# A change to a kernel

A Trainium2 kernel in raw Bass. Each change is traced through the code before it is run; then its result is given, and at the end why.

## The inputs

The reference program's inputs, by name, type and shape:

~~~text
x: float32 [6250, 256]
src: int32 [100000]
dst: int32 [100000]
L0_gnn_W: float32 [8, 256, 32]
L0_gnn_a_src: float32 [8, 32, 1]
L0_gnn_a_dst: float32 [8, 32, 1]
L0_ffn_gate_w: float32 [256, 16]
L0_ffn_gate_b: float32 [16]
L0_ffn_w1: float32 [16, 256, 512]
L0_ffn_b1: float32 [16, 512]
L0_ffn_w2: float32 [16, 512, 256]
L0_ffn_b2: float32 [16, 256]
L0_ffn_gamma: float32 [256]
L0_ffn_beta: float32 [256]
~~~

## The kernel

This version passes the check below. Parts that the changes do not touch are left out, as marked.

~~~python
from contextlib import ExitStack
import concourse.bass as bass
from concourse import mybir
from concourse.alu_op_type import AluOpType as ALU
ACT = mybir.ActivationFunctionType
AXIS_FREE = mybir.AxisListType.X
F32 = mybir.dt.float32
I32 = mybir.dt.int32
U32 = mybir.dt.uint32
P = 128
NODES = 6250
EDGES = 100000
HEADS, F_IN, F_OUT = 8, 256, 32
EXPERTS, HIDDEN, TOP_K = 16, 512, 2
LN_EPS = 1e-5
SUM_EPS = 1e-10
SLOPE = 0.2
FAR_BELOW = -1e30
EXP_TOP = 80.0
TILES = -(-NODES // P)
LAST_ROWS = NODES - (TILES - 1) * P
CHUNKS = -(-EDGES // P)
GROUP = 8
GROUPS = -(-(CHUNKS + TILES - 1) // GROUP)
STEPS = GROUPS * GROUP
STEP_BLOCKS = -(-STEPS // P)
ROW = F_IN + HEADS
AD = HEADS + 1
BATCH = 7
BATCHES = TILES // BATCH
SLOT_TILES = (NODES * TOP_K + EXPERTS * (P - 1)) // P
BLOCKS = EXPERTS * TILES
NO_ROW = 1 << 20
KC = F_IN // P
FC = HIDDEN // P
assert TILES % BATCH == 0 and SLOT_TILES <= P and ROW <= 512
class Marks:
    def __init__(self):
        self.at = {}
    def put(self, name, sem, value):
        assert name not in self.at, name
        self.at[name] = (sem, value)
class Queue:
    def __init__(self, marks, sem):
        self.marks, self.sem, self.count, self.items = marks, sem, 0, []
    def do(self, emit, name=None):
        if name is not None:
            self.count += 1
            self.marks.put(name, self.sem, self.count)
        self.items.append(("do", emit, self.sem if name is not None else None))
    def dma(self, emit, counter, name):
        counter[1] += 16
        if name is not None:
            self.marks.put(name, counter[0], counter[1])
        self.items.append(("dma", emit, counter[0]))
    def wait(self, *names):
        for name in names:
            self.items.append(("wait", name, None))
    def emit(self, eng):
        passed = {}
        for kind, what, sem in self.items:
            if kind == "wait":
                s, value = self.marks.at[what]
                if passed.get(s.name, 0) < value:
                    eng.wait_ge(s, value)
                    passed[s.name] = value
            else:
                ins = what(eng)
                if sem is not None:
                    ins.then_inc(sem, 16 if kind == "dma" else 1)
def build_program(nc, x, src, dst, w_gnn, a_src, a_dst, gate_w, gate_b, w1, b1, w2, b2, gamma, beta, out):
    ctx = ExitStack()
    with ctx:
        ctx.enter_context(nc.allow_non_contiguous_dma(reason="one dst per chunk, few and small"))
        def sb(name, shape, dt=F32):
            return ctx.enter_context(nc.sbuf_tensor(name, shape, dt))
        def dram(name, shape, dt=F32):
            return nc.dram_tensor(name, shape, dt, kind="Internal").ap()
        def sem(name):
            return ctx.enter_context(nc.semaphore(name))
        def counter(name):
            return [sem(name), 0]
        node_rows = dram("node_rows", [TILES * P, ROW])
        x_plus_xn = dram("x_plus_xn", [TILES * P, F_IN])
        x1_rows = dram("x1_rows", [TILES * P, F_IN])
        y0_rows = dram("y0_rows", [TILES * P, F_IN])
        choice_rows = dram("choice_rows", [TILES * P * TOP_K, F_IN])
        src_pad = dram("src_pad", [CHUNKS * P], I32)
        dst_pad = dram("dst_pad", [CHUNKS * P], I32)
        slot_table = dram("slot_table", [(BLOCKS + 1) * P, 1], I32)
        region0 = sb("region0", [P, EXPERTS * KC * HIDDEN])
        region1 = sb("region1", [P, EXPERTS * FC * F_IN])
# ... lines 93 to 98 left out
        acc_t = acc.rearrange("p (t c) -> p t c", c=ROW)
        over_chunks = region1[:, 0:10 * CHUNKS].rearrange("p (n c) -> p n c", c=CHUNKS)
        first_bc, delta_bc, iota_chunk, junk = [over_chunks[:, n, :] for n in range(4)]
        row_a, row_b, row_c, row_d = [over_chunks[0:1, n, :] for n in range(4, 8)]
        ends_i = over_chunks[0:1, 8:10, :].bitcast(I32)
        blank = region1[0:BLOCKS // BATCH, 10 * CHUNKS:10 * CHUNKS + BATCH * P].bitcast(I32)
        behind = TILES * ROW
        def next_behind(parts, width):
            nonlocal behind
            behind += width
            return region1[0:parts, behind - width:behind]
        rows_at = 3072 + 8 * ROW
        rows_i = region2[:, rows_at:rows_at + 2 * STEP_BLOCKS * P].rearrange("p (s m) -> p s m", m=P).bitcast(I32)
        rows_f = next_behind(P, 4 * P).rearrange("p (s m) -> p s m", m=P)
        w_cat = next_behind(P, KC * (ROW + HEADS)).rearrange("p (c m) -> p c m", c=KC)
# ... lines 114 to 124 left out
        logits, top_v, top_i, base = [
            region3[:, sum(cut[:n + 1]):sum(cut[:n + 2])].rearrange("p (t e) -> p t e", e=e)
            for n, e in enumerate((EXPERTS, 8, 8, EXPERTS))]
        top_i = top_i.bitcast(U32)
        iota_row_i = sb("iota_row_i", [P, P], I32)
# ... lines 130 to 133 left out
        before = sb("before", [P, P])
        ones = sb("ones", [P, P])
        kcol_i = sb("kcol_i", [P, STEP_BLOCKS], I32)
        kcol = sb("kcol", [P, STEP_BLOCKS])
        step_c = sb("step_c", [P, STEP_BLOCKS])
        step_ci = sb("step_ci", [P, STEP_BLOCKS], U32)
        step_d = sb("step_d", [P, STEP_BLOCKS])
        step_t = sb("step_t", [P, STEP_BLOCKS])
        step_t128 = sb("step_t128", [P, STEP_BLOCKS])
        step_tc = sb("step_tc", [P, STEP_BLOCKS])
        tile_row = sb("tile_row", [1, STEP_BLOCKS * P], I32)
        tfirst = sb("tfirst", [1, GROUPS])
        tile_base = sb("tile_base", [P, TILES, AD])
# ... lines 147 to 195 left out
        bank = [ctx.enter_context(nc.psum_tensor(f"bank{i}", [P, 512], F32)) for i in range(8)]
        marks = Marks()
        V = Queue(marks, sem("vector_done"))
        S = Queue(marks, sem("scalar_done"))
        T = Queue(marks, sem("tensor_done"))
        G = Queue(marks, sem("pool_done"))
        D = Queue(marks, sem("sync_done"))
        def copy_s(out_, in_):
            return lambda e: e.activation(out_, in_, ACT.Copy)
        ld = {n: counter(f"ld_{n}") for n in ("dstcopy", "srccopy", "ends", "wg", "gate", "b1")}
        D.dma(lambda e: e.dma_start(dst_pad[0:EDGES].rearrange("(a b) -> a b", a=16),
# ... lines 207 to 209 left out
        D.dma(lambda e: e.dma_start(ends_i[:, 0, :], dst.rearrange("(a n) -> a n", a=1)[:, 0:EDGES:P]),
              ld["ends"], None)
        D.dma(lambda e: e.dma_start(ends_i[:, 1, 0:CHUNKS - 1],
                                    dst.rearrange("(a n) -> a n", a=1)[:, P - 1:EDGES:P]), ld["ends"], None)
        D.dma(lambda e: e.dma_start(ends_i[:, 1, CHUNKS - 1:CHUNKS],
                                    dst.rearrange("(a n) -> a n", a=1)[:, EDGES - 1:EDGES]), ld["ends"], "ends")
        for c in range(KC):
            D.dma(lambda e, c=c: e.dma_start(w_cat[:, c, 0:F_IN].rearrange("p (h o) -> p h o", o=F_OUT),
                                             w_gnn[:, c * P:(c + 1) * P, :].rearrange("h p o -> p h o")),
                  ld["wg"], None)
        for n, a in enumerate((a_src, a_dst)):
            D.dma(lambda e, n=n, a=a: e.dma_start(
                a_bc[:, n, :], a.rearrange("h o x -> (x h o)").partition_broadcast(P)), ld["wg"], "wg" if n == 1 else None)
# ... lines 223 to 229 left out
                x[r0:r0 + full * P, :].rearrange("(t p) f -> p t f", p=P)), xl[q],
                ("x", q) if full == BATCH else None)
        D.wait("x_tail")
        D.dma(lambda e: e.dma_start(x_all[0:LAST_ROWS, TILES - 1, :], x[(TILES - 1) * P:NODES, :]),
              xl[BATCHES - 1], ("x", BATCHES - 1))
        G.do(lambda e: e.memset(pad_i[:, 0:P], 0), None)
        G.do(lambda e: e.memset(pad_i[:, P:2 * P], -1), "pad")
        G.do(lambda e: e.iota(iota_row_i[:, :], [[1, P]], base=0, channel_multiplier=0))
        G.do(lambda e: e.iota(iota_col_i[:, :], [[0, 1]], base=0, channel_multiplier=1))
        G.do(lambda e: e.iota(kcol_i[:, :], [[P, STEP_BLOCKS]], base=0, channel_multiplier=1))
        G.do(lambda e: e.iota(junk.bitcast(I32), [[1, CHUNKS]], base=0, channel_multiplier=0), "iotas")
        G.do(lambda e: e.memset(blank[:, :], NO_ROW), "blank")
        G.do(lambda e: e.iota(dest_i[:, :, :], [[2 * P, TILES], [1, TOP_K]], base=0, channel_multiplier=2),
             "dest")
        S.wait("pad")
        tail = CHUNKS * P - EDGES
        S.dma(lambda e: e.dma_start(src_pad[EDGES:].rearrange("(a n) -> a n", a=1), pad_i[:, 0:tail]),
              ld["srccopy"], "src_pad")
        S.dma(lambda e: e.dma_start(dst_pad[EDGES:].rearrange("(a n) -> a n", a=1), pad_i[:, P:P + tail]),
              ld["dstcopy"], "dst_pad")
        S.dma(lambda e: e.dma_start(gate_sb[:, :, :], gate_w.rearrange("(c p) e -> p c e", p=P)),
              ld["gate"], None)
        S.dma(lambda e: e.dma_start(gate_b_bc[:, :], gate_b.partition_broadcast(P)), ld["gate"], "gate")
        S.dma(lambda e: e.dma_start(b1_rows[:, :], b1), ld["b1"], None)
        S.dma(lambda e: e.dma_start(gamma_bc[:, :], gamma.partition_broadcast(P)), ld["b1"], None)
        S.dma(lambda e: e.dma_start(beta_bc[:, :], beta.partition_broadcast(P)), ld["b1"], "b1")
        tb = counter("blank_dma")
        S.wait("blank")
        S.dma(lambda e: e.dma_start(
            slot_table[0:BLOCKS * P, :].rearrange("(p n) o -> p (n o)", n=BATCH * P), blank[:, :]), tb, None)
        S.dma(lambda e: e.dma_start(
            slot_table[BLOCKS * P:, :].rearrange("(a n) o -> a (n o)", a=1), blank[0:1, 0:P]), tb, "table0")
        V.wait("iotas")
        V.do(lambda e: e.tensor_copy(iota_row[:, :], iota_row_i[:, :]))
        V.do(lambda e: e.tensor_copy(iota_col[:, :], iota_col_i[:, :]))
        V.do(lambda e: e.tensor_copy(kcol[:, :], kcol_i[:, :]))
        V.do(lambda e: e.tensor_copy(iota_chunk, junk.bitcast(I32)), "iota_f")
        V.wait("iota_f")
        V.do(lambda e: e.tensor_scalar(ident[:, :], iota_row[:, :], iota_col[:, :], None, ALU.is_equal))
        V.do(lambda e: e.tensor_scalar(before[:, :], iota_row[:, :], iota_col[:, :], None, ALU.is_gt))
        V.do(lambda e: e.memset(ones[:, :], 1.0), "consts")
        V.do(lambda e: e.tensor_scalar(row_ok[:, :], iota_col[:, :], float(LAST_ROWS), None, ALU.is_lt))
        V.do(lambda e: e.memset(tile_base[:, :, HEADS:AD], 1.0))
        V.do(lambda e: e.memset(neg_max[:, 0:1], -FAR_BELOW))
        V.do(lambda e: e.memset(run_max[:, 0:1], FAR_BELOW), "inits")
        V.wait("ends")
        V.do(lambda e: e.tensor_scalar(ends_i[:, :, :], ends_i[:, :, :], 7, None, ALU.arith_shift_right), "t0")
        V.wait("t0")
        V.do(lambda e: e.tensor_copy(row_a[:, :], ends_i[:, 0, :]))
        V.do(lambda e: e.tensor_copy(row_b[:, :], ends_i[:, 1, :]))
        V.do(lambda e: e.memset(row_d[:, :], 1.0), "t1")
        V.wait("t1")
        V.do(lambda e: e.scalar_tensor_tensor(row_b[:, :], row_b[:, :], 1.0, row_a[:, :], ALU.add,
                                              ALU.subtract), "t2")
        V.wait("t2")
        V.do(lambda e: e.tensor_tensor_scan(row_c[:, :], row_d[:, :], row_b[:, :], 0.0, ALU.mult, ALU.add),
             "t3")
        V.wait("t3")
        V.do(lambda e: e.tensor_tensor(row_c[:, :], row_c[:, :], row_b[:, :], ALU.subtract), "t4")
        V.wait("t4")
        V.do(lambda e: e.tensor_tensor(row_d[:, :], row_a[:, :], row_c[:, :], ALU.subtract), "t5")
        T.wait("consts", "t5")
        for n, row in enumerate((row_c, row_d)):
            for b in range(2):
                lo, hi = b * 512, min(CHUNKS, b * 512 + 512)
                T.do(lambda e, n=n, b=b, row=row, lo=lo, hi=hi: e.matmul(
                    bank[4 + 2 * n + b][:, 0:hi - lo], ones[0:1, :], row[:, lo:hi], start=True, stop=True),
                    ("chunk_bc", n, b))
        for n, to in enumerate((first_bc, delta_bc)):
            for b in range(2):
                lo, hi = b * 512, min(CHUNKS, b * 512 + 512)
                S.wait(("chunk_bc", n, b))
                S.do(copy_s(to[:, lo:hi], bank[4 + 2 * n + b][:, 0:hi - lo]), ("chunk_sb", n, b))
        def step_tables():
            V.wait(("chunk_sb", 1, 1))
            for b in range(STEP_BLOCKS):
                V.do(lambda e, b=b: e.tensor_scalar(junk, first_bc, kcol[:, b:b + 1], 0.0, ALU.is_le, ALU.add,
                                                    accum_out=step_c[:, b:b + 1]), ("count", b))
                V.wait(("count", b))
                yield
            V.do(lambda e: e.tensor_scalar(step_c[:, :], step_c[:, :], -1.0, None, ALU.add), "step_c")
            V.wait("step_c")
            V.do(lambda e: e.tensor_copy(step_ci[:, :], step_c[:, :]), "step_ci")
            for b in range(STEP_BLOCKS):
                V.do(lambda e, b=b: e.scalar_tensor_tensor(junk, iota_chunk, step_c[:, b:b + 1], delta_bc,
                                                           ALU.is_equal, ALU.mult,
                                                           accum_out=step_d[:, b:b + 1]), ("delta", b))
                V.wait(("delta", b))
                yield
            V.do(lambda e: e.tensor_tensor(step_t[:, :], step_d[:, :], kcol[:, :], ALU.add), "step_t")
            V.wait("step_t")
            V.do(lambda e: e.tensor_scalar(step_t128[:, :], step_t[:, :], float(P), None, ALU.mult))
            V.do(lambda e: e.tensor_scalar(step_tc[:, :], step_t[:, :], float(TILES - 1), None, ALU.min), "step_tc")
            T.wait("step_tc", ("chunk_sb", 1, 1))
            for n, col in enumerate((step_tc, step_t)):
                for b in range(STEP_BLOCKS):
                    T.do(lambda e, n=n, b=b, col=col: e.transpose(
                        bank[4 + 2 * n + b // 4][0:1, (b % 4) * P:(b % 4 + 1) * P], col[:, b:b + 1], ident[:, :]),
                        ("tile_tr", n, b))
            V.wait(("tile_tr", 0, STEP_BLOCKS - 1))
            V.do(lambda e: e.tensor_copy(tile_row[:, 0:512], bank[4][0:1, :]))
            V.do(lambda e: e.tensor_copy(tile_row[:, 512:STEP_BLOCKS * P], bank[5][0:1, 0:STEP_BLOCKS * P - 512]),
                 "tile_row")
            V.wait(("tile_tr", 1, STEP_BLOCKS - 1))
            half = 512 // GROUP
            V.do(lambda e: e.tensor_copy(tfirst[:, 0:half], bank[6][0:1, 0:512:GROUP]))
            V.do(lambda e: e.tensor_copy(tfirst[:, half:GROUPS], bank[7][0:1, 0:(GROUPS - half) * GROUP:GROUP]),
                 "tfirst")
            yield
            rows_d = [[counter(f"rows_dma{b}_{n}") for n in range(2)] for b in range(STEP_BLOCKS)]
            def fetch(b):
                if b == 0:
                    G.wait("step_ci", "src_pad", "dst_pad")
                for n, table in enumerate((src_pad, dst_pad)):
                    G.dma(lambda e, n=n, table=table: e.indirect_dma_start(
                        rows_i[:, 2 * b + n, :], None, table.rearrange("(c e) -> c e", e=P),
                        bass.IndirectOffsetOnAxis(step_ci[:, b:b + 1], 0)), rows_d[b][n], ("rows", b, n))
            for b in range(4):
                fetch(b)
                yield
            for b in range(STEP_BLOCKS):
                for n in range(2):
                    slot = 2 * (b % 2) + n
                    V.wait(("rows", b, n))
                    if b >= 2:
                        V.wait(("rows_tr", b - 2, n))
                    if n == 0:
                        V.do(lambda e, slot=slot, b=b, n=n: e.tensor_copy(rows_f[:, slot, :], rows_i[:, 2 * b + n, :]),
                             ("rows_f", b, n))
                    else:
                        V.do(lambda e, slot=slot, b=b, n=n: e.tensor_scalar(
                            rows_f[:, slot, :], rows_i[:, 2 * b + n, :], step_t128[:, b:b + 1], None, ALU.subtract),
                            ("rows_f", b, n))
                    T.wait(("rows_f", b, n))
                    if b >= 2:
                        T.wait(("rows_sb", b - 2, n))
                    elif b == 0:
                        T.wait("tfirst")
                    T.do(lambda e, slot=slot: e.transpose(bank[4 + slot][:, 0:P], rows_f[:, slot, :],
                                                          ident[:, :]), ("rows_tr", b, n))
                    w = min(P, STEPS - b * P)
                    to = (src_idx, dloc)[n][:, b * P:b * P + w]
                    S.wait(("rows_tr", b, n))
                    S.do(copy_s(to, bank[4 + slot][:, 0:w]), ("rows_sb", b, n))
                if b + 4 < STEP_BLOCKS:
                    fetch(b + 4)
                yield
        tmp_a = region2[:, 7 * 1024:7 * 1024 + F_IN]
        for c in range(KC):
            for n in range(2):
                V.wait("wg")
                V.do(lambda e, c=c, n=n: e.tensor_tensor(tmp_a, w_cat[:, c, 0:F_IN], a_bc[:, n, :], ALU.mult),
                     ("wa", c, n))
                V.wait(("wa", c, n))
                V.do(lambda e, c=c, n=n: e.tensor_reduce(
                    w_cat[:, c, F_IN + HEADS * n:F_IN + HEADS * (n + 1)],
                    tmp_a.rearrange("p (h o) -> p h o", o=F_OUT), AXIS_FREE, ALU.add), ("w_cat", c, n))
                V.wait(("w_cat", c, n))
        xn_buf = region2[:, 0:1024].rearrange("p (s f) -> p s f", f=F_IN)
        xt_buf = region2[:, 1024:2048].rearrange("p (s f) -> p s f", f=F_IN)
        s_buf = region2[:, 2048:3072].rearrange("p (s f) -> p s f", f=F_IN)
        h_buf = region2[:, 3072:3072 + 8 * ROW].rearrange("p (s c) -> p s c", c=ROW)
        h_out = [counter(f"h_out{i}") for i in range(2)]
        s_out = [counter(f"s_out{i}") for i in range(4)]
        def var_plus_eps(tag, t0, n):
            V.wait((tag, "aggr", t0 + n - 1))
            V.do(lambda e: e.tensor_scalar(var_eps[:, t0:t0 + n], mean_var[:, t0:t0 + n, 1], LN_EPS, None,
                                           ALU.add), (tag, "var_eps", t0))
        def root(tag, t0, n):
            S.wait((tag, "var_eps", t0))
            S.do(lambda e: e.activation(std[:, t0:t0 + n], var_eps[:, t0:t0 + n], ACT.Sqrt), (tag, "std", t0))
        def var_std(tag, t0, n):
            var_plus_eps(tag, t0, n)
            root(tag, t0, n)
        def inv_std(tag, t0, n, rstd=rstd):
            V.wait((tag, "std", t0))
            V.do(lambda e: e.reciprocal(rstd[:, t0:t0 + n], std[:, t0:t0 + n]), (tag, "rstd", t0))
        def many_stats(tag, t0, tile_ap):
            for t in range(t0, t0 + BATCH + 1):
                if t < t0 + BATCH:
                    V.do(lambda e, t=t: e.bn_stats(stats[:, t % BATCH, :], tile_ap(t)), (tag, "stats", t))
                if t > t0:
                    V.wait((tag, "stats", t - 1))
                    V.do(lambda e, t=t: e.bn_aggr(mean_var[:, t - 1, :], stats[:, (t - 1) % BATCH, :]),
                         (tag, "aggr", t - 1))
        H_GROUP = 4
        def a_stats(q):
            V.wait(("x", q))
            many_stats("A", q * BATCH, lambda t: x_all[:, t, :])
            var_std("A", q * BATCH, BATCH)
# ... lines 420 to 424 left out
        for t in range(TILES):
            q, s4 = t // BATCH, t % 4
            next(tables, None)
            if t > TILES // 2 and t % 3 == 0 and blanked < TILES:
                n = min(7, TILES - blanked)
                if blanked == 0:
                    G.wait(("delta", STEP_BLOCKS - 1), "tfirst", "table0")
                G.do(lambda e, lo=blanked * ROW, hi=(blanked + n) * ROW: e.memset(acc[:, lo:hi], 0.0),
                     ("acc0", blanked))
                blanked += n
# ... lines 435 to 441 left out
            V.do(lambda e, t=t, s4=s4: e.tensor_scalar(
                xn_buf[:, s4, :], x_all[:, t, :], mean_var[:, t, 0:1], rstd[:, t:t + 1], ALU.subtract,
                ALU.mult), ("A_xn", t))
            G.wait(("A_xn", t))
            if t >= 4:
# ... lines 447 to 488 left out
        assert blanked == TILES and next(tables, "end") == "end"
        marks.put("acc0", *marks.at[("acc0", TILES - 7)])
        H_OUTS = (TILES - 1) // H_GROUP + 1
        T.wait("b1", ("A_h", TILES - 1), ("A_ad", TILES - 1))
# ... lines 493 to 502 left out
        SLOTS = len(gathered)
        row_in = [counter(f"row_in{i}") for i in range(SLOTS)]
        for g in range(GROUPS):
            if g == 0:
                for i in (H_OUTS - 2, H_OUTS - 1):
                    G.wait(("h_out", i))
                G.wait(("rows_sb", STEP_BLOCKS - 1, 0))
                for t in range(TILES - 4, TILES):
                    G.wait(("s_out", t))
# ... lines 512 to 522 left out
        TR_BANKS, Z_BANKS, M_BANK, AGG_BANKS = (0, 1), (2, 3), 4, (5, 6, 7)
        def b_onehot(g, js):
            if g >= GROUPS:
                return
            if g == 0:
                V.wait(("rows_sb", STEP_BLOCKS - 1, 1))
            if g >= 3:
                V.wait(("agg", g - 3, GROUP - 1))
            for j in js:
                k = g * GROUP + j
                V.do(lambda e, g=g, j=j, k=k: e.tensor_scalar(
                    onehot[:, (g % 3) * GROUP + j, :], iota_row[:, :], dloc[:, k:k + 1], None, ALU.is_equal),
                    ("onehot", g, j) if j % 4 == 3 else None)
        def b_transposes(g, halves=(0, 1)):
# ... lines 537 to 550 left out
        def b_attn_dst(g):
# ... lines 552 to 556 left out
            def emit(e, g=g):
                _, tiles = nc.values_load_multi_w_load_instructions(
                    tile_row[0:1, g * GROUP:(g + 1) * GROUP], engines=[mybir.EngineType.PE], min_val=0,
                    max_val=TILES - 1, skip_runtime_bounds_check_because="the value was clamped on chip")
                flat = tile_base[:, :, :].rearrange("p t c -> p (t c)")
                for j in range(GROUP):
                    ins = e.matmul(bank[Z_BANKS[g % 2]][:, j * AD:(j + 1) * AD], onehot_t[:, j, :],
                                   flat[:, bass.ds(tiles[j] * AD, AD)], start=True, stop=True)
                return ins
            T.do(emit, ("ad_mm", g))
            S.wait(("ad_mm", g))
# ... lines 568 to 573 left out
        def b_logits(g):
# ... lines 575 to 582 left out
            V.wait(("z_add", g))
            V.do(lambda e: e.scalar_tensor_tensor(zg, zg, SLOPE, zg, ALU.mult, ALU.max), ("z_relu", g))
            b_onehot(g + 1, (1,))
            V.wait(("z_relu", g), ("cap", g))
            V.do(lambda e: e.tensor_tensor(zg, zg, cap[:, g % 2, :].unsqueeze(2).broadcast_to(
                [P, GROUP, HEADS]), ALU.min), ("z_cap", g))
            b_onehot(g + 1, (2,))
            V.wait(("z_cap", g))
            if g >= 2:
                V.wait(("max_tr", g - 2))
            V.do(lambda e: e.tensor_reduce(zmax[:, g % 2:g % 2 + 1], zg.rearrange("p j h -> p (j h)"),
                                           AXIS_FREE, ALU.max), ("zmax", g))
            b_onehot(g + 1, (3,))
        def b_max_tr(g):
            T.wait(("zmax", g))
            if g >= 1:
                T.wait(("gmax", g - 1))
            T.do(lambda e: e.transpose(bank[M_BANK][0:1, 0:P], zmax[:, g % 2:g % 2 + 1], ident[:, :]),
                 ("max_tr", g))
        def b_max(g):
            V.wait(("max_tr", g))
            V.do(lambda e: e.tensor_reduce(gmax[:, g % 2:g % 2 + 1], bank[M_BANK][0:1, 0:P], AXIS_FREE,
                                           ALU.max), ("gmax", g))
            V.wait(("gmax", g))
            V.do(lambda e: e.tensor_tensor(run_max[:, g + 1:g + 2], run_max[:, g:g + 1],
                                           gmax[:, g % 2:g % 2 + 1], ALU.max), ("run_max", g))
        def b_max_bc(g):
            T.wait(("run_max", g))
            if g >= 1:
                T.wait(("neg_max", g - 1))
            T.do(lambda e: e.matmul(bank[M_BANK][:, P + 8:P + 9], ones[0:1, :], run_max[:, g + 1:g + 2],
                                    start=True, stop=True), ("max_bc", g))
        def b_exp(g):
            S.wait(("max_bc", g))
            S.do(lambda e: e.activation(neg_max[:, g + 1:g + 2], bank[M_BANK][:, P + 8:P + 9], ACT.Copy,
                                        scale=-1.0), ("neg_max", g))
            S.wait(("neg_max", g), ("z_cap", g))
            S.do(lambda e: e.activation(gathered[g % SLOTS][:, :, F_IN:ROW], z[:, g % 2, :, :], ACT.Exp,
                                        bias=neg_max[:, g + 1:g + 2]), ("p", g))
            S.do(lambda e: e.activation(fall[:, g:g + 1], neg_max[:, g:g + 1], ACT.Exp, scale=-1.0,
                                        bias=neg_max[:, g + 1:g + 2]), ("fall", g))
        def b_weigh(g, quarter):
            V.wait(("p", g))
            js = slice(quarter * 2, quarter * 2 + 2)
            hv = gathered[g % SLOTS][:, js, 0:F_IN].rearrange("p j (h o) -> p j h o", o=F_OUT)
            pv = gathered[g % SLOTS][:, js, F_IN:ROW].unsqueeze(3).broadcast_to([P, 2, HEADS, F_OUT])
            V.do(lambda e: e.tensor_tensor(hv, hv, pv, ALU.mult), ("weigh", g, quarter))
        def b_aggregate(g, js):
            for j in js:
                k = g * GROUP + j
                T.wait(("weigh", g, j // 2))
                if k >= 3:
                    T.wait(("add", (k - 3) // GROUP, (k - 3) % GROUP))
                T.do(lambda e, g=g, j=j, k=k: e.matmul(
                    bank[AGG_BANKS[k % 3]][:, 0:ROW], onehot[:, (g % 3) * GROUP + j, :],
                    gathered[g % SLOTS][:, j, :], start=True, stop=True), ("agg", g, j))
        add_tiles = {}
        def b_add_tiles(g):
            def load(e):
                _, add_tiles[g] = nc.values_load_multi_w_load_instructions(
                    tile_row[0:1, g * GROUP:(g + 1) * GROUP], engines=[mybir.EngineType.DVE], min_val=0,
                    max_val=TILES - 1, skip_runtime_bounds_check_because="the value was clamped on chip")
            if g == 0:
                V.wait("acc0", "tile_row")
            V.do(load)
        def b_add(g, j):
# ... lines 649 to 654 left out
            def emit(e):
                rows = acc[:, bass.ds(add_tiles[g][j] * ROW, ROW)]
                new = bank[AGG_BANKS[k % 3]][:, 0:ROW]
                if j == 0:
                    return e.scalar_tensor_tensor(rows, rows, fall[:, g:g + 1], new, ALU.mult, ALU.add)
                return e.tensor_tensor(rows, rows, new, ALU.add)
            V.do(emit, ("add", g, j))
        w1_ld = counter("ld_w1")
        def load_w1(part):
            e0, c = part // KC * 4, part % KC
            if part == 0:
                D.wait(("A_xn", TILES - 1), ("A_s", TILES - 1))
            D.dma(lambda e: e.dma_start(
                w1_sb.rearrange("p (x c f) -> p x c f", c=KC, f=HIDDEN)[:, e0:e0 + 4, c, :],
                w1[e0:e0 + 4, c * P:(c + 1) * P, :].rearrange("x p f -> p x f")), w1_ld,
                "w1" if e0 + 4 == EXPERTS and c == KC - 1 else None)
# ... lines 671 to 710 left out
        LAST = ("add", GROUPS - 1, GROUP - 1)
# ... lines 712 to 715 left out
        V.do(lambda e: e.tensor_scalar(late[:, :], bank[0][:, 0:GROUPS], iota_col[:, :], -FAR_BELOW,
                                       ALU.is_gt, ALU.mult), "late")
        V.wait("late")
        V.do(lambda e: e.tensor_tensor(late[:, :], late[:, :], neg_max[:, 1:GROUPS + 1], ALU.add), "late2")
        V.wait("late2")
        V.do(lambda e: e.tensor_reduce(late_min[:, :], late[:, :], AXIS_FREE, ALU.min), "late_min")
        V.wait("late_min")
        V.do(lambda e: e.tensor_scalar(late_min[:, :], late_min[:, :], neg_max[:, GROUPS:GROUPS + 1], EXP_TOP,
                                       ALU.subtract, ALU.min), "late3")
        S.wait("late3")
        S.do(lambda e: e.activation(late_min[:, :], late_min[:, :], ACT.Exp), "late4")
        T.wait("late4", "late")
        T.do(lambda e: e.transpose(bank[0][0:1, 0:P], late_min[:, :], ident[:, :]), "eps_tr")
        V.wait("eps_tr")
        V.do(lambda e: e.tensor_scalar(eps_row[:, :], bank[0][0:1, 0:P], SUM_EPS, None, ALU.mult), "eps_row")
        T.wait("eps_row")
        T.do(lambda e: e.matmul(bank[1][:, 0:TILES], ones[0:1, :], eps_row[:, 0:TILES], start=True, stop=True),
             "eps_bc")
        V.wait("eps_bc")
        V.do(lambda e: e.tensor_copy(eps_bc[:, :], bank[1][:, 0:TILES]), "eps")
        V.do(lambda e: e.tensor_scalar(base[:, 0, :], iota_row[:, 0:EXPERTS], float(TILES * P), None, ALU.mult),
             "base0")
        s_all = region2[:, 0:2 * BATCH * F_IN].rearrange("p (s t f) -> p s t f", s=2, f=F_IN)
# ... lines 739 to 746 left out
        def rows_of(table, q):
            return table[q * BATCH * P:(q + 1) * BATCH * P, :].rearrange("(t p) f -> p t f", p=P)
        def c_load(q):
            if q < 2:
                D.wait(("agg", GROUPS - 4 + q, GROUP - 1))
            else:
                D.wait(("x1_out", q - 2), ("C_y0", (q - 1) * BATCH - 1))
            D.dma(lambda e: e.dma_start(s_all[:, q % 2, :, :], rows_of(x_plus_xn, q)), s_in[q % 2], ("s_in", q))
        def c_residual(q):
# ... lines 756 to 766 left out
            V.do(lambda e: e.tensor_tensor(
                hv, hv, rsum[:, t0:t0 + BATCH, :].unsqueeze(3).broadcast_to([P, BATCH, HEADS, F_OUT]),
                ALU.mult), ("C_gat", q))
            V.wait(("C_gat", q), ("s_in", q))
            V.do(lambda e: e.tensor_tensor(s_all[:, q % 2, :, :], acc_t[:, t0:t0 + BATCH, 0:F_IN],
# ... lines 772 to 778 left out
        def c_shift(q):
            t0 = q * BATCH
            inv_std("C", t0, BATCH)
            V.wait(("C", "rstd", t0))
            V.do(lambda e: e.scalar_tensor_tensor(shift[:, t0:t0 + BATCH], mean_var[:, t0:t0 + BATCH, 0], -1.0,
                                                  rstd[:, t0:t0 + BATCH], ALU.mult, ALU.mult), ("C_shift", q))
        def c_gate(t):
            q = t // BATCH
# ... lines 787 to 822 left out
        def c_choose(q):
# ... lines 824 to 830 left out
            for t in range(t0, t0 + BATCH):
                V.do(lambda e, t=t: e.max(top_v[:, t, :], logits[:, t, :]), ("C_top", t))
            for t in range(t0, t0 + BATCH):
                V.wait(("C_top", t))
# ... lines 835 to 840 left out
            for k in range(TOP_K):
                V.do(lambda e, k=k: e.tensor_tensor(
                    chosen[:, k, :, :], iota_row[:, 0:EXPERTS].unsqueeze(1).broadcast_to([P, BATCH, EXPERTS]),
                    top_f[:, :, k:k + 1].broadcast_to([P, BATCH, EXPERTS]), ALU.is_equal), ("C_ch", q, k))
            V.wait(("C_ch", q, 1))
            V.do(lambda e: e.tensor_tensor(both[:, :, :], chosen[:, 0, :, :], chosen[:, 1, :, :], ALU.add),
                 ("C_both0", q))
            V.wait(("C_both0", q))
            if q == BATCHES - 1:
                V.do(lambda e: e.tensor_scalar(both[:, BATCH - 1, :], both[:, BATCH - 1, :], row_ok[:, :], None,
                                               ALU.mult), ("C_both", q))
            else:
                marks.put(("C_both", q), *marks.at[("C_both0", q)])
            T.wait(("C_both", q))
            if q >= 1:
# ... lines 856 to 861 left out
        def c_slots(q):
# ... lines 863 to 876 left out
            V.do(lambda e: e.tensor_tensor(picked[:, :, :, :], chosen[:, :, :, :],
                                           rank[:, :, :].unsqueeze(1).broadcast_to([P, TOP_K, BATCH, EXPERTS]),
                                           ALU.mult), ("C_pick", q))
            V.wait(("C_pick", q))
            V.do(lambda e: e.tensor_reduce(pos_f[:, :, :], picked[:, :, :, :], AXIS_FREE, ALU.add),
# ... lines 882 to 884 left out
        def c_scatter(q):
            G.wait(("C_pos", q), "table0", "dest")
            for t in range(q * BATCH, (q + 1) * BATCH):
                rows = P if t < TILES - 1 else LAST_ROWS
                for k in range(TOP_K):
                    G.dma(lambda e, t=t, k=k, rows=rows: e.indirect_dma_start(
                        slot_table, bass.IndirectOffsetOnAxis(pos_i[0:rows, k, t:t + 1], 0),
                        dest_i[0:rows, t, k:k + 1], None), table_dma,
                        ("table", t) if k == TOP_K - 1 else None)
        def c_w2(q):
            nonlocal w2_at
            done = BATCH * (q + 1)
            while w2_at < EXPERTS and ((w2_at + 1) * FC * F_IN <= done * ROW or done == TILES):
                x_ = w2_at
                D.dma(lambda e, x_=x_: e.dma_start(
                    w2_sb.rearrange("p (x c f) -> p x c f", c=FC, f=F_IN)[:, x_, :, :],
                    w2[x_, :, :].rearrange("(c p) f -> p c f", p=P)), w2_ld,
                    "w2" if x_ == EXPERTS - 1 else None)
                w2_at += 1
# ... lines 904 to 932 left out
        V.wait("weight0")
        V.do(lambda e: e.tensor_tensor(weight[:, 1, :], weight[:, 1, :], weight[:, 0, :], ALU.mult), "weight1")
        V.wait(("C_base", TILES - 1))
        V.do(lambda e: e.tensor_tensor(cnt_f[:, :], base[:, TILES, :], base[:, 0, :], ALU.subtract), "d0")
        V.wait("d0")
        V.do(lambda e: e.tensor_scalar(cnt_f[:, :], cnt_f[:, :], float(P - 1), None, ALU.add), "d1")
        V.wait("d1")
        V.do(lambda e: e.tensor_copy(cnt_i[:, :], cnt_f[:, :]), "d2")
# ... lines 941 to 944 left out
        V.wait("d4")
        V.do(lambda e: e.tensor_tensor_scan(incl[:, :], ones[:, 0:EXPERTS], ntile[:, :], 0.0, ALU.mult,
                                            ALU.add), "d5")
        V.wait("d5")
        V.do(lambda e: e.tensor_tensor(excl[:, :], incl[:, :], ntile[:, :], ALU.subtract), "d6")
        V.do(lambda e: e.tensor_scalar(smalls[:, :], incl[:, :], iota_col[:, :], 0.0, ALU.is_le, ALU.add,
                                       accum_out=small[:, 0:1]), "d7")
        V.wait("d7", "d6")
        V.do(lambda e: e.scalar_tensor_tensor(smalls[:, :], iota_row[:, 0:EXPERTS], small[:, 0:1], excl[:, :],
                                              ALU.is_equal, ALU.mult, accum_out=small[:, 1:2]), "d8")
        V.wait("d8")
        V.do(lambda e: e.tensor_tensor(small[:, 2:3], iota_col[:, :], small[:, 1:2], ALU.subtract), "d9")
        V.wait("d9")
        V.do(lambda e: e.scalar_tensor_tensor(small[:, 3:4], small[:, 0:1], float(TILES), small[:, 2:3],
                                              ALU.mult, ALU.add), "d10")
        V.wait("d10")
        V.do(lambda e: e.tensor_scalar(small[:, 4:5], small[:, 3:4], float(BLOCKS), None, ALU.min), "d11")
        V.do(lambda e: e.tensor_scalar(small[:, 5:6], small[:, 0:1], float(EXPERTS - 1), None, ALU.min), "d12")
        V.wait("d11")
        V.do(lambda e: e.tensor_copy(blk_i[:, :], small[:, 4:5]), "blk")
# ... lines 965 to 980 left out
        V.wait("tok0")
        V.do(lambda e: e.tensor_scalar(token_u[:, :], token_u[:, :], float(NODES - 1), None, ALU.min), "token")
        XG = 4
        at = 0
        def take(n, w):
            nonlocal at
            v = region2[:, at:at + n * w].rearrange("p (s f) -> p s f", f=w)
            at += n * w
            return v
        xg_buf, xgt_buf = take(XG, F_IN), take(2, F_IN)
        w1_buf, hidt_buf, y_buf = take(2, KC * HIDDEN), take(2, HIDDEN), take(3, F_IN)
# ... lines 992 to 995 left out
        def d_gather(j):
            if j == 0:
                G.wait("token")
                for q in (BATCHES - 2, BATCHES - 1):
                    G.wait(("y_out", q), ("x1_out", q))
            if j >= XG:
                G.wait(("D_xtr", j - XG))
            G.dma(lambda e: e.indirect_dma_start(xg_buf[:, j % XG, :], None, y0_rows,
                                                 bass.IndirectOffsetOnAxis(token_u[:, j:j + 1], 0)),
                  xg_in[j % XG], ("xg", j))
        def d_scatter(j):
            G.wait(("D_y", j))
            G.dma(lambda e: e.indirect_dma_start(
                choice_rows, bass.IndirectOffsetOnAxis(dest_u[:, j:j + 1], 0), y_buf[:, j % 3, :], None,
                bounds_check=NODES * TOP_K - 1, oob_is_err=False), yb_out[j % 3], ("yb_out", j))
        X_BANKS, HIDT_BANKS, Y_BANKS = (0, 1), (2, 3), (6, 7)
# ... lines 1012 to 1026 left out
        def load_experts(queue, use, j):
            if j % GROUP == 0:
                n = min(GROUP, SLOT_TILES - j)
                def load(e):
                    _, experts[use] = nc.values_load_multi_w_load_instructions(
                        expert_row[0:1, j:j + n], engines=[e.engine], min_val=0, max_val=EXPERTS - 1,
                        skip_runtime_bounds_check_because="the value was clamped on chip")
                if j == 0:
                    queue.wait("expert_row")
                queue.do(load)
        def d_weights(j):
            if j == 0:
                V.wait("w1")
            if j >= 2:
                V.wait(("D_l1", j - 2))
            load_experts(V, "weights", j)
            def emit(e):
                x_ = experts["weights"][j % GROUP]
                return e.tensor_copy(w1_buf[:, j % 2, :],
                                     flat_w1[:, bass.ds(x_ * (KC * HIDDEN), KC * HIDDEN)])
            V.do(emit, ("D_w1", j))
        def d_layer1(j):
# ... lines 1049 to 1064 left out
            def emit_s(e):
                x_ = experts["b1"][j % GROUP]
                flat_b1 = b1_col[:, :, :].rearrange("p c e -> p (c e)")
                for f in range(FC):
                    ins = e.activation(hidt_buf[:, j % 2, f * P:(f + 1) * P],
                                       bank[HIDT_BANKS[j % 2]][:, f * P:(f + 1) * P], ACT.Relu,
                                       bias=flat_b1[:, bass.ds(x_ + f * EXPERTS, 1)])
                return ins
            S.do(emit_s, ("D_ht", j))
        def d_layer2(j):
# ... lines 1075 to 1080 left out
            def emit(e):
                x_ = experts["w2"][j % GROUP]
                for f in range(FC):
                    ins = e.matmul(bank[Y_BANKS[j % 2]][:, 0:F_IN], hidt_buf[:, j % 2, f * P:(f + 1) * P],
                                   flat_w2[:, bass.ds(x_ * (FC * F_IN) + f * F_IN, F_IN)],
                                   start=(f == 0), stop=(f == FC - 1))
                return ins
            T.do(emit, ("D_l2", j))
            V.wait(("D_l2", j))
# ... lines 1090 to 1094 left out
            def emit_y(e):
                x_ = experts["b2"][j % GROUP]
                return e.tensor_tensor(y_buf[:, j % 3, :], bank[Y_BANKS[j % 2]][:, 0:F_IN],
                                       b2_bc[:, bass.ds(x_ * F_IN, F_IN)], ALU.add)
            V.do(emit_y, ("D_y", j))
# ... lines 1100 to 1116 left out
        E_TILES = (2, 5, 7, 7, 7, 7, 7, 5, 2)
        assert sum(E_TILES) == TILES and max(E_TILES) <= BATCH
        e_first = [sum(E_TILES[:i]) for i in range(len(E_TILES))]
        E_SLOTS = 4
# ... lines 1121 to 1128 left out
        def e_load_x1(i):
            t0, n, s = e_first[i], E_TILES[i], i % E_SLOTS
            if i == 0:
                D.wait(("D_w1", SLOT_TILES - 1))
            if i == 2:
                D.wait(("D_l2", SLOT_TILES - 1))
            if i >= E_SLOTS:
                D.wait(("out", i - E_SLOTS))
            D.dma(lambda e: e.dma_start(e_x1[s][:, 0:n, :], x1_rows[t0 * P:(t0 + n) * P, :].rearrange(
                "(t p) f -> p t f", p=P)), e_x1in[s], ("e_x1", i))
        def e_load_choices(i):
            t0, n, s = e_first[i], E_TILES[i], i % E_SLOTS
            full = n if t0 + n < TILES else n - 1
            if i == 0:
                for j in range(SLOT_TILES - 3, SLOT_TILES):
                    D.wait(("yb_out", j))
            D.dma(lambda e: e.dma_start(
                e_ch[s][:, 0:full, :, :].rearrange("p t k f -> p t (k f)"),
                choice_rows[t0 * P * TOP_K:(t0 + full) * P * TOP_K, :].rearrange(
                    "(t p k) f -> p t (k f)", p=P, k=TOP_K)), e_chin[s],
                ("e_ch", i) if full == n else None)
            if full < n:
                V.wait(("E_y", e_first[i - E_SLOTS + 1] - 1))
                V.do(lambda e: e.memset(e_ch[s][:, n - 1, :, :], 0.0), "e_tail")
                D.wait("e_tail")
                D.dma(lambda e: e.dma_start(
                    e_ch[s][0:LAST_ROWS, n - 1, :, :].rearrange("p k f -> p (k f)"),
                    choice_rows[(TILES - 1) * P * TOP_K:NODES * TOP_K, :].rearrange(
                        "(p k) f -> p (k f)", k=TOP_K)), e_chin[s], ("e_ch", i))
        def e_shift(i):
            t0, n = e_first[i], E_TILES[i]
            inv_std("E", t0, n, rstd_y)
            V.wait(("E", "rstd", t0))
            V.do(lambda e: e.scalar_tensor_tensor(
                shift_y[:, t0:t0 + n], mean_var[:, t0:t0 + n, 0], -1.0, rstd_y[:, t0:t0 + n],
                ALU.mult, ALU.mult), ("E_shift", i))
        def e_y0(i):
            t0, n, s = e_first[i], E_TILES[i], i % E_SLOTS
            S.wait(("e_x1", i))
            for k in range(n):
                t = t0 + k
                S.do(lambda e, k=k, t=t: e.activation(e_y[s][:, k, :], e_x1[s][:, k, :], ACT.Identity,
                                                      bias=shift[:, t:t + 1], scale=rstd[:, t:t + 1]),
                     ("E_y0", t))
        def e_sum(i):
            t0, n, s = e_first[i], E_TILES[i], i % E_SLOTS
            V.wait(("e_ch", i), "weight1")
            for k in range(n + 3):
                if k < n:
                    t = t0 + k
                    V.wait(("E_y0", t))
                    V.do(lambda e, k=k, t=t: e.scalar_tensor_tensor(
                        e_y[s][:, k, :], e_ch[s][:, k, 0, :], weight[:, 0, t:t + 1], e_y[s][:, k, :],
                        ALU.mult, ALU.add), ("E_1", t))
                if 1 <= k <= n:
                    t = t0 + k - 1
                    V.wait(("E_1", t))
                    V.do(lambda e, k=k, t=t: e.scalar_tensor_tensor(
                        e_y[s][:, k - 1, :], e_ch[s][:, k - 1, 1, :], weight[:, 1, t:t + 1],
                        e_y[s][:, k - 1, :], ALU.mult, ALU.add), ("E_y", t))
                if 2 <= k <= n + 1:
                    t = t0 + k - 2
                    V.wait(("E_y", t))
                    V.do(lambda e, k=k, t=t: e.bn_stats(stats[:, t % BATCH, :], e_y[s][:, k - 2, :]),
                         ("E", "stats", t))
                if 3 <= k:
                    t = t0 + k - 3
                    V.wait(("E", "stats", t))
                    V.do(lambda e, t=t: e.bn_aggr(mean_var[:, t, :], stats[:, t % BATCH, :]),
                         ("E", "aggr", t))
                if k == 1 and i >= 1:
                    e_shift(i - 1)
            var_plus_eps("E", t0, n)
        pe_tiles, pe_bank, PE_BANKS = [], {}, 8
        def on_pe(k):
            return k in (1, 3, 4, 6)
        def e_finish(i):
            t0, n, s = e_first[i], E_TILES[i], i % E_SLOTS
            T.wait(("e_x1", i))
            G.wait(("e_x1", i))
            S.wait(("E_shift", i))
            for k in range(n):
                t = t0 + k
                S.do(lambda e, k=k, t=t: e.activation(
                    e_y[s][:, k, :], e_y[s][:, k, :], ACT.Identity, bias=shift_y[:, t:t + 1],
                    scale=rstd_y[:, t:t + 1]), ("E_n", t))
                if not on_pe(k):
                    G.wait(("E_y0", t))
                    G.do(lambda e, k=k: e.tensor_tensor(
                        e_x1[s][:, k, :], e_x1[s][:, k, :], beta_bc[:, :], ALU.add), ("E_x1b", t))
                G.wait(("E_n", t))
                G.do(lambda e, k=k: e.tensor_tensor(e_y[s][:, k, :], e_y[s][:, k, :], gamma_bc[:, :],
                                                    ALU.mult), ("E_g", t))
                if on_pe(k):
                    if len(pe_tiles) >= PE_BANKS:
                        T.wait(("E_out", pe_tiles[-PE_BANKS]))
                    pe_bank[t] = bank[len(pe_tiles) % PE_BANKS]
                    pe_tiles.append(t)
                    terms = ((ones[0:1, :], beta_bc[0:1, :]), (ident[:, :], e_x1[s][:, k, :]),
                             (ident[:, :], e_y[s][:, k, :]))
                    for m, (left, right) in enumerate(terms):
                        if m == 2:
                            T.wait(("E_g", t))
                        T.do(lambda e, t=t, m=m, left=left, right=right: e.matmul(
                            pe_bank[t][:, 0:F_IN], left, right, start=(m == 0), stop=(m == 2)),
                            ("E_mm", t) if m == 2 else None)
        def e_store(i):
            t0, n, s = e_first[i], E_TILES[i], i % E_SLOTS
            full = n if t0 + n < TILES else n - 1
            for k in range(n):
                t = t0 + k
                if on_pe(k):
                    S.wait(("E_mm", t))
                    S.do(copy_s(e_x1[s][:, k, :], pe_bank[t][:, 0:F_IN]), ("E_out", t))
                else:
                    V.wait(("E_g", t), ("E_x1b", t))
                    V.do(lambda e, k=k: e.tensor_tensor(e_x1[s][:, k, :], e_x1[s][:, k, :],
                                                        e_y[s][:, k, :], ALU.add), ("E_out", t))
            for pe in (False, True):
                D.wait(("E_out", t0 + max(k for k in range(n) if on_pe(k) == pe)))
            D.dma(lambda e: e.dma_start(
                out[t0 * P:(t0 + full) * P, :].rearrange("(t p) f -> p t f", p=P), e_x1[s][:, 0:full, :]),
                out_d[s], ("out", i) if full == n else None)
            if full < n:
                D.dma(lambda e: e.dma_start(out[(TILES - 1) * P:NODES, :], e_x1[s][0:LAST_ROWS, n - 1, :]),
                      out_d[s], ("out", i))
        T.wait(("D_y", SLOT_TILES - 1), ("D_y", SLOT_TILES - 2), ("D_ht", SLOT_TILES - 1))
        LAST_E = len(E_TILES) - 1
        for i in range(2):
            e_load_x1(i)
        for i in range(2):
            e_load_choices(i)
        for i in range(2, E_SLOTS):
            e_load_x1(i)
            e_load_choices(i)
        e_y0(0)
        e_y0(1)
        e_sum(0)
        root("E", 0, E_TILES[0])
        for i in range(LAST_E + 1):
            if i < LAST_E:
                e_sum(i + 1)
            else:
                e_shift(i)
            e_finish(i)
            if i + 2 <= LAST_E:
                e_y0(i + 2)
            e_store(i)
            if i < LAST_E:
                root("E", e_first[i + 1], E_TILES[i + 1])
            if i + E_SLOTS <= LAST_E:
# ... lines 1280 to 1285 left out
        def _(eng):
            D.emit(eng)
        @block.scalar
        def _(eng):
            S.emit(eng)
        @block.gpsimd
        def _(eng):
            G.emit(eng)
        @block.tensor
        def _(eng):
            T.emit(eng)
        @block.vector
        def _(eng):
            V.emit(eng)
_INS = ["x", "src", "dst", "L0_gnn_W", "L0_gnn_a_src", "L0_gnn_a_dst", "L0_ffn_gate_w", "L0_ffn_gate_b",
        "L0_ffn_w1", "L0_ffn_b1", "L0_ffn_w2", "L0_ffn_b2", "L0_ffn_gamma", "L0_ffn_beta"]
def kernel(**inputs):
# ... lines 1303 to 1308 left out
    for name in _INS:
        a = _np.ascontiguousarray(inputs[name])
        arrays[f"in_{name}"] = a
        args.append(nc.dram_tensor(f"in_{name}", a.shape, _mybir.dt.from_np(a.dtype), kind="ExternalInput").ap())
    args.append(nc.dram_tensor("out", (NODES, F_IN), _mybir.dt.float32, kind="ExternalOutput").ap())
    build_program(nc, *args)
    r = _run(nc, [arrays], core_ids=[0])
    return r.results[0]["out"]
~~~

## The check

Each version is built for the chip and then run in the instruction-level simulator with its race detector on. The run must end, and the outputs must be finite and agree with the reference within bounds. A version can fail by a data race, a semaphore race, a deadlock, NaN or inf, wrong values, a read of memory that it has not written, or a refusal by the build. The simulator fills memory that was never written with NaN and refuses most reads of bytes that still belong to an earlier tile.

## Change 1, to the kernel above

~~~diff
--- before.py
+++ after.py
@@ -302,20 +302,32 @@
                 S.do(copy_s(to[:, lo:hi], bank[4 + 2 * n + b][:, 0:hi - lo]), ("chunk_sb", n, b))
         def step_tables():
             V.wait(("chunk_sb", 1, 1))
-            for b in range(STEP_BLOCKS):
-                V.do(lambda e, b=b: e.tensor_scalar(junk, first_bc, kcol[:, b:b + 1], 0.0, ALU.is_le, ALU.add,
-                                                    accum_out=step_c[:, b:b + 1]), ("count", b))
+            windows = [(max(0, b * P - (TILES - 1)), min(CHUNKS, (b + 1) * P)) for b in range(STEP_BLOCKS)]
+            JUNKS = CHUNKS // (P + TILES - 1)
+            def junk_of(b, width):
+                at = b % JUNKS * (P + TILES - 1)
+                return junk[:, at:at + width]
+            for b, (lo, hi) in enumerate(windows):
+                if b >= JUNKS:
+                    V.wait(("count", b - JUNKS))
+                V.do(lambda e, b=b, lo=lo, hi=hi: e.tensor_scalar(
+                    junk_of(b, hi - lo), first_bc[:, lo:hi], kcol[:, b:b + 1], 0.0, ALU.is_le, ALU.add,
+                    accum_out=step_c[:, b:b + 1]), ("count", b))
+            for b, (lo, hi) in enumerate(windows):
                 V.wait(("count", b))
-                yield
-            V.do(lambda e: e.tensor_scalar(step_c[:, :], step_c[:, :], -1.0, None, ALU.add), "step_c")
-            V.wait("step_c")
+                V.do(lambda e, b=b, lo=lo: e.tensor_scalar(step_c[:, b:b + 1], step_c[:, b:b + 1],
+                                                           float(lo - 1), None, ALU.add), ("step_c", b))
+            yield
+            V.wait(("step_c", STEP_BLOCKS - 1))
             V.do(lambda e: e.tensor_copy(step_ci[:, :], step_c[:, :]), "step_ci")
-            for b in range(STEP_BLOCKS):
-                V.do(lambda e, b=b: e.scalar_tensor_tensor(junk, iota_chunk, step_c[:, b:b + 1], delta_bc,
-                                                           ALU.is_equal, ALU.mult,
-                                                           accum_out=step_d[:, b:b + 1]), ("delta", b))
-                V.wait(("delta", b))
-                yield
+            for b, (lo, hi) in enumerate(windows):
+                if b >= JUNKS:
+                    V.wait(("delta", b - JUNKS))
+                V.do(lambda e, b=b, lo=lo, hi=hi: e.scalar_tensor_tensor(
+                    junk_of(b, hi - lo), iota_chunk[:, lo:hi], step_c[:, b:b + 1], delta_bc[:, lo:hi],
+                    ALU.is_equal, ALU.mult, accum_out=step_d[:, b:b + 1]), ("delta", b))
+            yield
+            V.wait(("delta", STEP_BLOCKS - 1))
             V.do(lambda e: e.tensor_tensor(step_t[:, :], step_d[:, :], kcol[:, :], ALU.add), "step_t")
             V.wait("step_t")
             V.do(lambda e: e.tensor_scalar(step_t128[:, :], step_t[:, :], float(P), None, ALU.mult))
@@ -1201,7 +1213,7 @@
             var_plus_eps("E", t0, n)
         pe_tiles, pe_bank, PE_BANKS = [], {}, 8
         def on_pe(k):
-            return k in (1, 3, 4, 6)
+            return k % 2 == 1
         def e_finish(i):
             t0, n, s = e_first[i], E_TILES[i], i % E_SLOTS
             T.wait(("e_x1", i))
~~~

### Trace

**Step 1, inventory.**
- Hunk 1a adds `windows`, `JUNKS` and `junk_of`. They slice `junk`, `first_bc`, `iota_chunk` and `delta_bc`.
- Hunk 1b: the `count` loop runs on a window, uses rotating junk slots and has no wait after each trip.
- Hunk 1c: a new per-column correction of `step_c`, marks `("step_c", b)`, replaces the single mark `"step_c"`.
- Hunk 1d: the `delta` loop is windowed in the same way. Yields drop from 7+7 to 1+1.
- Hunk 2: `on_pe(k)` changes from (1,3,4,6) to odd k. It touches the e_finish/e_store split, the PSUM banks and the marks `E_x1b`, `E_mm`, `E_out`.

**Step 2, constants.** TILES = 49, CHUNKS = 782, GROUPS = ceil(830/8) = 104, STEPS = 832, STEP_BLOCKS = 7. The windows are b0 (0,128), b1 (80,256), b2 (208,384), b3 (336,512), b4 (464,640), b5 (592,768), b6 (720,782). The widths are 128, then 176 five times, then 62. JUNKS = 782 // 176 = 4, and the highest slot ends at 3*176+176 = 704, inside 782. All slices stay in bounds and are SBUF fp32 operands with unit step.

**Step 3, does the windowed count equal the full count?** `row_c` is an exclusive running sum of (last tile − first tile + 1), so first[c] = c + crossings before c. With destinations in order, as the bound in GROUPS also assumes, crossings lie in 0..48, so c ≤ first[c] ≤ c+48. Block b holds k in 128b..128b+127. For c < lo = 128b−48, first[c] ≤ 128b−1 ≤ k, so each omitted low chunk would have counted one, which is exactly lo. For c ≥ 128(b+1), first[c] > k, so it counts zero. The correction `float(lo - 1)` gives lo + window count − 1, the old value. At b=0 the added number is −1, at b=1 it is 79, at b=6 it is 719.

**Step 4, can `step_c` fall outside the delta window?** The equality needs lo ≤ step_c ≤ hi−1. At c = lo for b ≥ 1, first ≤ 128b−48+48 = 128b ≤ k, so the window count is at least 1. At b=0, first[0] = 0. The upper end is hi−1 when all count. At b=6 a late k such as 895 counts all 62: 719+62 = 781, the last chunk, inside (720,782). `iota_chunk[:, lo:hi]` keeps absolute chunk numbers, so exactly one element matches and `step_d` is unchanged.

**Step 5, junk overlap in the count loop.** Trips 0..3 write slots 0, 176, 352, 528, which are disjoint. Trip 4 rewrites slot 0 after `V.wait(("count", 0))`; trips 5 and 6 wait for counts 1 and 2. The original reader of `junk`, the copy to `iota_chunk`, carries `"iota_f"`, which was waited on. The accumulator outputs are separate columns of `step_c`. Removing the waits places accumulating instructions back to back. The Trainium skill describes an accumulating op as a main instruction followed by an accumulator read, and the Vector queue as strict FIFO, so each read precedes the next main instruction.

**Step 6, the correction loop.** Trip b waits for `("count", b)`, then reads and writes column b. Counts 0..2 are already passed, so `passed` skips them; the waits for 3..6 are emitted. Could a later increment meet an earlier wait? All increments of `vector_done` come from one FIFO engine, each by 1, so value v is reached only by the v-th instruction. `step_ci` reads all columns after `("step_c", 6)`, the largest value so far. No printed line still names plain `"step_c"`; G uses `"step_ci"`.

**Step 7, the delta loop.** Its slots were last written by counts 4, 5, 6 and 3, all covered by the wait for `("step_c", 6)`. Each delta reads its own corrected column, also covered. Trips 4..6 wait for deltas 0..2. `step_t` reads every `step_d` column after `V.wait(("delta", 6))`. The lambdas bind b, lo and hi as defaults, so late emission keeps the right numbers. Nothing is read unwritten: S wrote all 782 columns of `first_bc` and `delta_bc` before `("chunk_sb", 1, 1)`.

**Step 8, fewer yields.** There are now 1+1+1+4+7 = 14 yields instead of 26, and 49 `next` calls, so `next(tables, "end") == "end"` holds. The transposes move to t=2, the first four fetches to t=3..6, the row blocks to t=7..13. Deadlock question: every wait in the generator names an item already placed when the wait is placed (`tile_tr` after its T items, `("rows_tr", b-2, n)` after block b−2, `src_pad` before the loop). Placing a segment earlier adds no forward wait among these. The parts of the tile loop left out are not printed, so their banks cannot be read there.

**Step 9, aliases hit earlier.** `rows_i` occupies region2 5184..6976; `h_buf` ends at 5184 and `tmp_a` starts at 7168. `rows_f` sits behind column 12936 in region1, past acc. `w_cat` computation is ahead of all table segments on V with its waits. The `acc` memset starts at t=27 on G after `("delta", 6)`, `"tfirst"` and `"table0"`; delta 6 is the last V access to the four chunk arrays, so the wait still protects them. The buffers of `src_idx` and `dloc` are declared in unprinted lines and remain an open point.

**Step 10, on_pe in e_finish.** For n=2 the PE tile is {1}; for n=5 {1,3}; for n=7 {1,3,5}. Tiles k=4 and 6 now take G's beta addition after `("E_y0", t)`, gamma, then V's sum after `E_g` and `E_x1b`. Tile 5 goes to T: its ident matmul reads `e_x1` after `("e_x1", i)`, the third term after `E_g`, and S overwrites `e_x1` only after `E_mm`. Both branches yield x1 + beta + gamma·n.

**Step 11, banks and the store.** PE tiles cycle over 8 banks and tile m waits for E_out of m−8. A group adds at most 3, so that E_out was placed in an earlier e_store; no cycle forms. The three-term group fills 256 columns of one bank, start on the first only. In e_store, `max(...)` gives False→0, True→1 for n=2; 4 and 3 for n=5; 6 and 5 for n=7. Neither set is empty. V and S are FIFO, so these marks cover every tile. Reuse of `e_x1` and `e_y` four groups later passes through `("out", i-4)` and then `("e_x1", i)`, so all old readers are finished, the new V readers at k=4 and 6 included.

**Step 12, weighing.** No fault emerged. The riskiest new access is the delta search in a 176-wide window, closed by c ≤ first[c] ≤ c+48. Next is junk reuse, closed by `V.wait(("count", b - JUNKS))` and the wait for `("step_c", STEP_BLOCKS - 1)`. The remaining doubt is the unseen tile-loop code beside earlier table work. The forecast is that the version passes.

Verdict before the run: it passes the check (chance of passing: 91 in 100).

### Result

The version passed the check.

## Why change 1 passed

A near version failed with a data race:

~~~text
RaceCondition: Single-core race (core 0)
WRITE(region1) without proper synchronization with prior op WRITE(region1) which is DVE instruction #45, but this WRITE is only synchronized with DVE instructions through #43.
Prior Instruction I-26380 : DVE TensorScalarPtr out=[dt.float32@region1_set+2346:[[16384, 128], [1, 128]], dt.float32@step_c_set:[[7, 128], [1, 1]]] in=[dt.float32@region1_set:[[16384, 128], [1, 128]], dt.float32@kcol_set:[[7, 128], [1, 1]], 0] op0=AluOpType.is_le reverse0=False op1=AluOpType.add reverse1=False apply_transpose=False is_tensor_scalar_addr=False is_scalar_tensor_tensor=False is_tensor_tensor_scan=False negate_second_output=False  update:S[vector_done]++1
[cut]
~~~

From that version to this one:

~~~diff
--- before.py
+++ after.py
@@ -304,7 +304,13 @@
             V.wait(("chunk_sb", 1, 1))
             windows = [(max(0, b * P - (TILES - 1)), min(CHUNKS, (b + 1) * P)) for b in range(STEP_BLOCKS)]
+            JUNKS = CHUNKS // (P + TILES - 1)
+            def junk_of(b, width):
+                at = b % JUNKS * (P + TILES - 1)
+                return junk[:, at:at + width]
             for b, (lo, hi) in enumerate(windows):
+                if b >= JUNKS:
+                    V.wait(("count", b - JUNKS))
                 V.do(lambda e, b=b, lo=lo, hi=hi: e.tensor_scalar(
-                    junk[:, 0:hi - lo], first_bc[:, lo:hi], kcol[:, b:b + 1], 0.0, ALU.is_le, ALU.add,
+                    junk_of(b, hi - lo), first_bc[:, lo:hi], kcol[:, b:b + 1], 0.0, ALU.is_le, ALU.add,
                     accum_out=step_c[:, b:b + 1]), ("count", b))
             for b, (lo, hi) in enumerate(windows):
@@ -316,6 +322,8 @@
             V.do(lambda e: e.tensor_copy(step_ci[:, :], step_c[:, :]), "step_ci")
             for b, (lo, hi) in enumerate(windows):
+                if b >= JUNKS:
+                    V.wait(("delta", b - JUNKS))
                 V.do(lambda e, b=b, lo=lo, hi=hi: e.scalar_tensor_tensor(
-                    junk[:, 0:hi - lo], iota_chunk[:, lo:hi], step_c[:, b:b + 1], delta_bc[:, lo:hi],
+                    junk_of(b, hi - lo), iota_chunk[:, lo:hi], step_c[:, b:b + 1], delta_bc[:, lo:hi],
                     ALU.is_equal, ALU.mult, accum_out=step_d[:, b:b + 1]), ("delta", b))
             yield
~~~

The easiest place to break was `junk`, the unused main output of each accumulating instruction. The near version wrote `junk[:, 0:hi - lo]` on every trip and had dropped the wait after each trip, so count 0 (128 columns) and count 1 (176 columns) wrote overlapping columns with no wait between them.

The message shows this. The prior instruction writes region1 at offset 2346, which is 3 × 782, the start of `junk`. It is 128 wide with `is_le`, and reads from region1's start, so it is count 0. The later write is not named; likely it is count 1.

The passing version gives trips 0 to 3 the disjoint starts 0, 176, 352 and 528. Trips 4 to 6 reuse a slot only behind `V.wait(("count", b - JUNKS))`. The delta loop had the same overlap, and the same slots together with `V.wait(("delta", b - JUNKS))` close it. Its first use of each slot is covered by the wait for `("step_c", STEP_BLOCKS - 1)`.

The deciding rule follows from the message together with the diff, which changes only the `junk` slots and their waits: the checker wants a wait or an explicit drain between overlapping writes even on one Vector queue. The old kernel had it in `V.wait(("count", b))` and `V.wait(("delta", b))` on each trip.

The narrow search holds because c ≤ first[c] ≤ c+48 for ordered destinations, and `float(lo - 1)` restores the omitted chunks.

On a chip. No chip run of this version is shown, and a pass in the simulator leaves that open.

The trace in hindsight. The forecast was right. Steps 5 and 7 decided it: they found disjoint slots for four trips and a wait for each reuse, exactly what the near version lacked. Recounted: widths 128, five of 176, and 62; highest slot end 704; 14 yields against 26; memset from t=27.

Steps 8 and 9 left open the unprinted tile-loop code and the buffers of `src_idx` and `dloc`. The pass settles both for the checker only. Steps 3 and 4 are confirmed as to values, and steps 10 and 11 as to the new PE split.

To carry over. When waits between accumulating Vector instructions are removed to let them run back to back, check the discarded main output as well as the accumulator column: overlapping scratch writes with no wait or explicit drain between them need separate slots, and each reused slot a wait or an explicit drain that covers its previous writer.
